# A change to a kernel

A Trainium2 kernel in raw Bass. Each change is traced through the code before it is run; then its result is given, and at the end why.

## The inputs

From the reference program:

~~~python
kernel_name = 'mk_adaln_attn_ffn_d2_seqx_r4_374d90'
~~~

The reference program's inputs, by name, type and shape:

~~~text
x: float32 [4, 512, 512]
fside_BxSxS_0: float32 [4, 512, 512]
cond_512: float32 [4, 128]
L0_cond_w: float32 [512]
L0_cond_u: float32 [512]
L0_attn_in_proj_w: float32 [2368, 512]
L0_attn_conv_w: float32 [1280, 4]
L0_attn_dt_bias: float32 [64]
L0_attn_A_log: float32 [64]
L0_attn_D: float32 [64]
L0_attn_norm_w: float32 [1024]
L0_attn_out_proj_w: float32 [512, 1024]
L0_cond2_w: float32 [512]
L0_cond2_u: float32 [512]
L0_ffn_w1: float32 [2048, 512]
L0_ffn_w2: float32 [512, 2048]
L1_cond_w: float32 [512]
L1_cond_u: float32 [512]
L1_attn_Wq: float32 [512, 2048]
L1_attn_Wk: float32 [512, 512]
L1_attn_Wv: float32 [512, 512]
L1_attn_Wo: float32 [2048, 512]
L1_cond2_w: float32 [512]
L1_cond2_u: float32 [512]
L1_ffn_W: float32 [512, 512]
L1_ffn_ln_w: float32 [512]
L1_ffn_ln_b: float32 [512]
~~~

## The kernel

This version passes the check below. Parts that the changes do not touch are left out, as marked.

~~~python
from contextlib import ExitStack
import numpy as np
import concourse.bass as bass
from concourse import mybir
F32 = mybir.dt.float32
BF16 = mybir.dt.bfloat16
ALU = mybir.AluOpType
ACT = mybir.ActivationFunctionType
AX = mybir.AxisListType
P = 128
B, S, C = 4, 512, 512
CT = C // P
TT = S // P
HID, STATE, HEADS, CONV, CHUNK = 1024, 128, 64, 4, 64
HP = HID // HEADS
HT = HID // P
HPT = P // HP
NCH = S // CHUNK
INNER = 4 * C
QH, KVH, HD = 32, 8, 64
QT = QH * HD // P
ROUND = 12582912.0
BIG = 1.0e30
EXP_LN = "natural_log_exp_and_others"
def apart(eng, k):
    eng.sem_inc(k.apart[eng.engine], 1)
class Link:
    def __init__(self, eng, sem, per, start):
        self.eng, self.sem, self.per, self.start, self.n = eng, sem, per, start, 0
    def __call__(self, ins):
        self.n += 1
        ins.then_inc(self.sem, 1)
        self.eng.wait_ge(self.sem, self.start + self.n)
    def close(self):
        assert self.n == self.per, (self.sem, self.n, self.per)
class Cond:
    def __init__(self, nc, work, cin, setup, which):
        self.nc, self.setup, self.which, self.cin = nc, setup, which, cin
        self.slots = r = work.shape[1] // 9
        self.f, self.ek, self.e, self.ekv, self.ve, self.nf, self.nb, self.df, self.db = (
            work[:, r * i:r * i + r, :] for i in range(9))
        self.past = B * (which - setup.first)
        (self.x_landed, self.clamped, self.exps, self.products, self.scanned, self.sums, self.den_ready, self.inverse,
         self.sigmoid, self.ready, self.order, self.ln_done, *self.f_landed) = setup.cond_sems
    def sync(self, sp, b, x_dram, f_dram):
        n = b + self.past
        sp.dma_start(self.cin[:, :, :], x_dram[b, :, :].rearrange("(j p) t -> p j t", p=P)).then_inc(self.x_landed, 16)
        for j in range(CT):
            if j >= self.slots:
                sp.wait_ge(self.products, n * 12 + 3 * (j - self.slots + 1))
                apart(sp, self.setup)
                sp.wait_ge(self.clamped, n * 8 + 2 * (j - self.slots + 1))
                apart(sp, self.setup)
            sp.dma_start(self.f[:, j % self.slots, :], f_dram[b, j * P:(j + 1) * P, :]).then_inc(self.f_landed[j % 2], 16)
    def scalar(self, act, b):
        nc, n = self.nc, b + self.past
        act.wait_ge(self.x_landed, n * 16 + 16)
        nc.scalar.activation(self.cin[:, :, :], self.cin[:, :, :], ACT.Sigmoid).then_inc(self.sigmoid, 1)
        nc.scalar.preload_act_table_set(EXP_LN)
        def exps(j):
            q = j % self.slots
            act.wait_ge(self.clamped, n * 8 + 2 * j + 2)
            nc.scalar.activation(self.ek[:, q, :], self.ek[:, q, :], ACT.Exp).then_inc(self.exps, 1)
            yield
            nc.scalar.activation(self.e[:, q, :], self.e[:, q, :], ACT.Exp).then_inc(self.exps, 1)
            yield
        def inverse(j):
            q = j % self.slots
            act.wait_ge(self.den_ready, n * 4 + j + 1)
            nc.scalar.activation(self.df[:, q, :], self.df[:, q, :], ACT.Ln).then_inc(self.ln_done, 1)
            yield
            act.wait_ge(self.ln_done, n * 4 + j + 1)
            nc.scalar.activation(self.df[:, q, :], self.df[:, q, :], ACT.Exp, scale=-1.0).then_inc(self.inverse, 1)
            yield
        lag = self.slots - 1
        for j in range(CT + lag):
            if j < CT:
                yield from exps(j)
            if j >= lag:
                yield from inverse(j - lag)
    def gpsimd(self, pool, b):
        nc, n = self.nc, b + self.past
        def products(j):
            q = j % self.slots
            pool.wait_ge(self.exps, n * 8 + 2 * j + 2)
            pool.wait_ge(self.f_landed[j % 2], n * 32 + 16 * (j // 2) + 16)
            nc.gpsimd.tensor_tensor(self.ekv[:, q, :], self.ek[:, q, :], self.f[:, q, :], ALU.mult).then_inc(self.products, 1)
            yield
            nc.gpsimd.tensor_tensor(self.e[:, q, :], self.e[:, q, :], self.ek[:, q, :], ALU.subtract).then_inc(self.products, 1)
            yield
            pool.wait_ge(self.products, n * 12 + 3 * j + 2)
            nc.gpsimd.tensor_tensor(self.ve[:, q, :], self.e[:, q, :], self.f[:, q, :], ALU.mult).then_inc(self.products, 1)
            yield
        def sums(j):
            q = j % self.slots
            pool.wait_ge(self.scanned, n * 16 + 4 * j + 4)
            nc.gpsimd.tensor_tensor(self.db[:, q, :], self.db[:, q, :], self.e[:, q, :], ALU.add).then_inc(self.sums, 1)
            yield
            nc.gpsimd.tensor_tensor(self.nb[:, q, :], self.nb[:, q, :], self.ve[:, q, :], ALU.add).then_inc(self.sums, 1)
            yield
        lag = self.slots - 1
        for j in range(CT + lag):
            if j < CT:
                yield from products(j)
            if j >= lag:
                yield from sums(j - lag)
    def vector(self, v, b):
        nc, setup, w, n = self.nc, self.setup, self.which, b + self.past
        one = bass.ds(b, 1) if not isinstance(b, int) else slice(b, b + 1)
        def clamp(j):
            q = j % self.slots
            v.wait_ge(self.f_landed[j % 2], n * 32 + 16 * (j // 2) + 16)
            if j >= self.slots:
                v.wait_ge(self.sums, n * 8 + 2 * (j - self.slots) + 2)
            nc.vector.tensor_scalar(self.ek[:, q, :], self.f[:, q, :], 30.0, None, ALU.min).then_inc(self.clamped, 1)
            nc.vector.tensor_scalar(self.e[:, q, :], self.f[:, q, :], setup.u[:, w, j:j + 1], 30.0, ALU.add, ALU.min).then_inc(self.clamped, 1)
        def finish(j):
            q = j % self.slots
            v.wait_ge(self.inverse, n * 4 + j + 1)
            nc.vector.scalar_tensor_tensor(out=self.nf[:, q, :], in0=self.nf[:, q, :], scalar=setup.gain[:, one],
                                           in1=self.df[:, q, :], op0=ALU.mult, op1=ALU.mult).then_inc(self.order, 1)
            yield
            v.wait_ge(self.order, n * 12 + 3 * j + 3)
            v.wait_ge(self.sigmoid, n + 1)
            nc.vector.tensor_tensor(self.cin[:, j, :], self.nf[:, q, :], self.cin[:, j, :], ALU.mult).then_inc(self.ready, 1)
            yield
        def scan(j, out, x, back):
            q = j % self.slots
            decay = setup.decay[:, w, j, one].broadcast_to([P, S])
            way = slice(None, None, -1) if back else slice(None)
            nc.vector.tensor_tensor_scan(out[:, q, way], decay, x[:, q, way], 0.0, ALU.mult, ALU.add).then_inc(self.scanned, 1)
        def sums(j):
            q = j % self.slots
            v.wait_ge(self.sums, n * 8 + 2 * j + 2)
            v.wait_ge(self.scanned, n * 16 + 4 * j + 4)
            nc.vector.tensor_tensor(self.df[:, q, :], self.df[:, q, :], self.db[:, q, :], ALU.add).then_inc(self.order, 1)
            yield
            nc.vector.tensor_tensor(self.nf[:, q, :], self.nf[:, q, :], self.nb[:, q, :], ALU.add).then_inc(self.order, 1)
            v.wait_ge(self.order, n * 12 + 3 * j + 2)
            nc.vector.tensor_scalar(self.df[:, q, :], self.df[:, q, :], 1e-8, None, ALU.max).then_inc(self.den_ready, 1)
            yield
        def middle(j):
            v.wait_ge(self.exps, n * 8 + 2 * j + 2)
            scan(j, self.db, self.ek, True)
            yield
            v.wait_ge(self.products, n * 12 + 3 * j + 3)
            scan(j, self.nb, self.ekv, True)
            yield
            scan(j, self.df, self.ek, False)
            yield
            scan(j, self.nf, self.ekv, False)
            yield
            yield from sums(j)
        if self.slots == 1:
            for j in range(CT):
                clamp(j)
                yield
                yield from middle(j)
                yield from finish(j)
        else:
            for j in range(CT + 2):
                if j < CT:
                    clamp(j)
                    yield
                if j >= 2:
                    yield from finish(j - 2)
                if 1 <= j <= CT:
                    yield from middle(j - 1)
def whole(part):
    for _ in part:
        pass
def passes(eng, body):
    with eng.Fori(0, B - 1) as b:
        body(b, True)
    body(B - 1, False)
class Consts:
    pass
def setup_phase(nc, ctx, a):
    k = Consts()
    k.apart = {e.engine: ctx.enter_context(nc.semaphore(f"apart_{n}"))
               for n, e in (("sync", nc.sync), ("tensor", nc.tensor), ("gpsimd", nc.gpsimd))}
    k.cond_sems = [ctx.enter_context(nc.semaphore(f"cond_{n}")) for n in (
        "x_landed clamped exps products scanned sums den_ready inverse sigmoid ready order ln_done f_landed0 f_landed1").split()]
    k.ident = ctx.enter_context(nc.sbuf_tensor("ident", [P, P], F32))
    k.identb = ctx.enter_context(nc.sbuf_tensor("identb", [P, P], BF16))
    k.ones = ctx.enter_context(nc.sbuf_tensor("ones", [P, P], F32))
    k.u = ctx.enter_context(nc.sbuf_tensor("u", [P, 4, CT], F32))
    k.decay = ctx.enter_context(nc.sbuf_tensor("decay", [P, 4, CT, B], F32))
    k.gain = ctx.enter_context(nc.sbuf_tensor("gain", [P, B], F32))
    with ExitStack() as c:
        w = c.enter_context(nc.sbuf_tensor("w", [P, 4 * CT], F32))
        cond = c.enter_context(nc.sbuf_tensor("condT", [P, B], F32))
        tf = c.enter_context(nc.sbuf_tensor("tf", [P, B], F32))
        half = c.enter_context(nc.sbuf_tensor("half", [P, B], F32))
        ps = c.enter_context(nc.psum_tensor("tf_ps", [P, B], F32))
        landed, ones, summed, sig, dec, done, first = (c.enter_context(nc.semaphore(f"setup_{n}"))
                                                for n in ("landed", "ones", "summed", "sig", "dec", "done", "first"))
        with nc.Block() as block:
            @block.sync
            def _(sp):
                sp.dma_start(w[:, :], a["wT"]).then_inc(landed, 16)
                sp.dma_start(k.u[:, :, :], a["uT"]).then_inc(landed, 16)
                sp.dma_start(cond[:, :], a["condT"]).then_inc(landed, 16)
                sp.dma_start(k.ident[:, :], a["ident"]).then_inc(landed, 16)
                sp.dma_start(k.identb[:, :], a["identb"]).then_inc(landed, 16)
            @block.tensor
            def _(pe):
                pe.wait_ge(landed, 80)
                pe.wait_ge(ones, 1)
                nc.tensor.matmul(ps[:, :], k.ones[:, :], cond[:, :], start=True, stop=True).then_inc(summed, 1)
            @block.scalar
            def _(act):
                act.wait_ge(landed, 80)
                nc.scalar.activation(w[:, :], w[:, :], ACT.Exp).then_inc(dec, 1)
                act.wait_ge(dec, 1)
                nc.scalar.activation(w[:, :], w[:, :], ACT.Exp, scale=-1.0).then_inc(dec, 1)
                act.wait_ge(summed, 1)
                nc.scalar.activation(tf[:, :], ps[:, :], ACT.Sigmoid).then_inc(sig, 1)
            @block.vector
            def _(v):
                nc.vector.memset(k.ones[:, :], 1.0).then_inc(ones, 1)
                v.wait_ge(sig, 1)
                nc.vector.tensor_scalar(k.gain[:, :], tf[:, :], 0.2, 0.8, ALU.mult, ALU.add).then_inc(first, 1)
                nc.vector.tensor_scalar(half[:, :], tf[:, :], 0.5, 0.5, ALU.mult, ALU.add).then_inc(first, 1)
                v.wait_ge(first, 2)
                v.wait_ge(dec, 2)
                nc.vector.tensor_tensor(k.decay[:, :, :, :].rearrange("p w j b -> p (w j) b"),
                                        w[:, :].unsqueeze(2).broadcast_to([P, 4 * CT, B]),
                                        half[:, :].unsqueeze(1).broadcast_to([P, 4 * CT, B]), ALU.mult).then_inc(done, 1)
                v.wait_ge(done, 1)
    return k
def mamba_phase(nc, a, k, x_in, x_out):
    with ExitStack() as c:
        def sb(n, shape, dt=F32):
            return c.enter_context(nc.sbuf_tensor("m_" + n, shape, dt))
        def sem(n):
            return c.enter_context(nc.semaphore("m_" + n))
        win = sb("win", [P, CT, 2 * HID + 2 * STATE + HEADS])
        wout = sb("wout", [P, HT, C])
        convw = sb("convw", [P, 10, CONV])
        dvec = sb("dvec", [P, HT])
        normw = sb("normw", [P, HT])
        dtb = sb("dtb", [HEADS, 2])
        aneg = sb("aneg", [HEADS, 1])
        reset = sb("reset", [HEADS, S])
        expand = sb("expand", [P, HT, P])
        sel = sb("sel", [P, HEADS], BF16)
        selmask = sb("selmask", [P, HEADS, CHUNK], BF16)
        ind = sb("ind", [3 * NCH, TT, P], BF16)
        i64 = sb("i64", [HEADS, HEADS])
        cin = sb("cin", [P, CT, S])
        xc = sb("xc", [P, 10, S])
        xeo = sb("xeo", [P, 2, 2, TT, P])
        y = sb("y", [P, HT, S])
        xdec = y[:, :, :].rearrange("p m (t e) -> p (m t) e", t=TT)
        btok = sb("btok", [P, TT, 2, STATE])
        rows = sb("rows", [3 * NCH, HEADS * CHUNK], BF16)
        work = sb("work", [P, 18, S])
        prev = work[:, 0:14, :].rearrange("p (n h) e -> p n (h e)", h=2)
        dt_v, dt_e, dt_u, dt_l, dt_t, dA, dAc, dd = (work[0:HEADS, i, :] for i in range(8))
        r1, r2 = work[0:HEADS, 8, :], work[0:HEADS, 9, :]
        dtd = sb("dtd", [P, S])
        dtt = sb("dtt", [P, TT, P])
        eacc = sb("eacc", [P, S])
        parts = sb("parts", [HEADS, 3, S], BF16)
        neg12 = sb("neg12", [P, S], BF16)
        neg3i = sb("neg3i", [P, S], BF16)
        cdd = work[0:HEADS, 10, :].rearrange("p (n h) -> p n h", n=NCH)
        cd = sb("cd", [P, NCH, HEADS])
        cd8 = sb("cd8", [HEADS, NCH])
        cbs = sb("cbs", [P, TT, CHUNK])
        xpad = sb("xpad", [P, 2, CONV - 1 + S])
        acc = sb("acc", [P, 2, S])
        lmat = sb("lmat", [P, 3, HPT, CHUNK])
        ex = sb("ex", [P, 2, S])
        t1 = sb("t1", [P, S])
        yt = sb("yt", [P, S])
        rinv = ex[:, 0, :]
        eps = sb("eps", [P, 1])
        xres = xpad[:, :, CONV - 1:]
        bank = [c.enter_context(nc.psum_tensor(f"m_bank{i}", [P, 512], F32)) for i in range(8)]
        scratch = a["scratch"]
        cond = Cond(nc, work, cin, k, 0)
        weights = sem("weights")
        pe_in, pe_bt, pe_dt, pe_xt1, pe_cb, pe_cd, pe_st, pe_xt2, pe_yo, pe_ex, pe_seg, pe_yd, pe_ssq, pe_out = (
            sem("pe_" + n) for n in "in bt dt xt1 cb cd st xt2 yo ex seg yd ssq out".split())
        pe_z = sem("pe_z")
        act_evac, act_silu, act_dt, act_exp, act_ex, act_sq, act_rinv, act_zs, act_w, act_neg = (
            sem("act_" + n) for n in "evac silu dt exp ex sq rinv zs w neg".split())
        dv_conv, dv_taps, dv_bt, dv_dtt, dv_xdec, dv_cb, dv_cd, dv_st, dv_xeo, dv_m, dv_y, dv_res, dv_order, dv_init = (
            sem("dv_" + n) for n in "conv taps bt dtt xdec cb cd st xeo m y res order init".split())
        dv_yorder, dv_parts, dv_cdsb, dv_restmp = (sem("dv_" + n) for n in "yorder parts cdsb restmp".split())
        pool_st, pool_res = sem("pool_st"), sem("pool_res")
        pool_init = sem("pool_init")
        scr_out, scr_in = sem("scr_out"), sem("scr_in")
        res_in = [sem("res_in0"), sem("res_in1")]
        stored = sem("stored")
        NORDER = 9
        block = c.enter_context(nc.Block())
        @block.sync
        def _(sp):
            for dst, src in ((win[:, :, :], a["winT"]), (wout[:, :, :], a["woutT"]), (convw[:, :, :], a["convw"]),
                             (dvec[:, :], a["dvec"]), (normw[:, :], a["normw"]), (dtb[:, :], a["dtb"]),
                             (reset[:, :], a["reset"]), (expand[:, :, :], a["expand"]), (sel[:, :], a["sel"]),
                             (selmask[:, :, :], a["selmask"]), (ind[:, :, :], a["ind"]), (i64[:, :], a["ident"][0:64, 0:64]),
                             (neg3i[64:128, :], a["i64rep"])):
                sp.dma_start(dst, src).then_inc(weights, 16)
            with sp.Fori(0, B) as b:
                sp.wait_ge(pe_z, b * HT)
                apart(sp, k)
                sp.wait_ge(pe_yo, b * HT)
                apart(sp, k)
                cond.sync(sp, b, x_in, a["fT"])
                sp.wait_ge(dv_parts, b * 7 + 5)
                apart(sp, k)
                sp.dma_start(scratch.rearrange("k h t -> h k t"), parts[:, :, :]).then_inc(scr_out, 16)
                sp.wait_ge(scr_out, b * 16 + 16)
                apart(sp, k)
                sp.wait_ge(pe_seg, b * 32)
                apart(sp, k)
                for i in range(3):
                    sp.dma_start(rows[i * NCH:(i + 1) * NCH, :].rearrange("c (h l) -> c h l", h=HEADS),
                                 scratch[i, :, :].rearrange("h (c l) -> c h l", c=NCH)).then_inc(scr_in, 16)
                sp.wait_ge(dv_conv, b * 10 + 10)
                apart(sp, k)
                for o in range(CT):
                    if o >= 2:
                        sp.wait_ge(dv_res, b * CT + o - 1)
                        apart(sp, k)
                        sp.wait_ge(stored, b * 64 + 16 * (o - 1))
                        apart(sp, k)
                    sp.dma_start(xres[:, o % 2, :], x_in[b, o * P:(o + 1) * P, :]).then_inc(res_in[o % 2], 16)
                    if o >= 1:
                        sp.wait_ge(dv_res, b * CT + o)
                        apart(sp, k)
                        sp.dma_start(x_out[b, (o - 1) * P:o * P, :], xres[:, (o - 1) % 2, :]).then_inc(stored, 16)
                sp.wait_ge(dv_res, b * CT + CT)
                apart(sp, k)
                sp.dma_start(x_out[b, (CT - 1) * P:CT * P, :], xres[:, (CT - 1) % 2, :]).then_inc(stored, 16)
                sp.wait_ge(stored, b * 64 + 64)
                apart(sp, k)
        @block.tensor
        def _(pe):
# ... lines 344 to 346 left out
            with pe.Fori(0, B) as b:
                def in_proj(n, first, width, out):
                    for i in range(CT):
                        if n < 11:
                            if n == 0:
                                pe.wait_ge(cond.ready, (b + cond.past) * CT + i + 1)
                        mm = nc.tensor.matmul(out[0:width, :], win[:, i, first:first + width], cin[:, i, :],
                                              start=(i == 0), stop=(i == CT - 1))
                    return mm
# ... lines 356 to 484 left out
                def silu(i):
                    act.wait_ge(dv_conv, b * 10 + i + 1)
                    nc.scalar.activation(xc[:, i, :], acc[:, i % 2, :], ACT.Silu).then_inc(act_silu, 1)
# ... lines 488 to 537 left out
        def _(pool):
            nc.gpsimd.memset(btok[:, :, :, :], 0.0).then_inc(pool_init, 1)
            nc.gpsimd.memset(xeo[:, :, :, :, :], 0.0).then_inc(pool_init, 1)
            nc.gpsimd.memset(eacc[:, :], 0.0).then_inc(pool_init, 1)
            with pool.Fori(0, B) as b:
                whole(cond.gpsimd(pool, b))
                pool.wait_ge(dv_cdsb, b + 1)
                for n in range(1, NCH - 1):
                    pool.wait_ge(dv_st, b * 14 + 2 * n)
                    nc.gpsimd.tensor_tensor(prev[:, n, :].rearrange("p (h e) -> p h e", h=HEADS),
                                            prev[:, n - 1, :].rearrange("p (h e) -> p h e", h=HEADS),
                                            cd[:, n, :].unsqueeze(2).broadcast_to([P, HEADS, HP]), ALU.mult).then_inc(pool_st, 1)
# ... lines 550 to 642 left out
                        n = m * TT + t
                        v.wait_ge(act_exp, b * 32 + n + 1)
                        nc.vector.tensor_tensor(lmat[:, n % 3, :, :], lmat[:, n % 3, :, :], cbs[:, t, :].unsqueeze(1).broadcast_to([P, HPT, CHUNK]),
                                                ALU.mult).then_inc(dv_m, 1)
                    v.wait_ge(act_ex, b * HT + m + 1)
                    v.wait_ge(pe_yo, b * HT + m + 1)
                    yl(nc.vector.tensor_tensor(t1[:, CHUNK:], bank[m % 2][:, CHUNK:], ex[:, m % 2, CHUNK:], ALU.mult))
                    v.wait_ge(pe_yd, b * 32 + (m + 1) * TT)
                    for q in range(2):
                        yl(nc.vector.tensor_tensor(yt[:, :].rearrange("p (t q l) -> p t q l", q=2, l=CHUNK)[:, :, q, :],
                                                   bank[5 + q][:, 0:TT * CHUNK].rearrange("p (t l) -> p t l", l=CHUNK),
                                                   t1[:, :].rearrange("p (t q l) -> p t q l", q=2, l=CHUNK)[:, :, q, :], ALU.add))
                    yl(nc.vector.scalar_tensor_tensor(out=yt[:, :], in0=xc[:, m, :], scalar=dvec[:, m:m + 1], in1=yt[:, :], op0=ALU.mult, op1=ALU.add))
                    v.wait_ge(act_zs, b * HT + m + 1)
                    nc.vector.tensor_tensor(y[:, m, :], y[:, m, :], yt[:, :], ALU.mult).then_inc(dv_y, 1)
                    v.wait_ge(dv_y, b * HT + m + 1)
                yl.close()
                rl = Link(v, dv_restmp, CT, b * CT)
                v.wait_ge(act_rinv, b * 2 + 2)
                for o in range(CT):
                    v.wait_ge(pe_out, b * CT + o + 1)
                    tmp = (yt[:, :], ex[:, 1, :])[o % 2]
                    rl(nc.vector.tensor_tensor(tmp, bank[o % 2][:, :], rinv, ALU.mult))
                    v.wait_ge(res_in[o % 2], b * 32 + 16 * (o // 2) + 16)
                    nc.vector.tensor_tensor(xres[:, o % 2, :], xres[:, o % 2, :], tmp, ALU.add).then_inc(dv_res, 1)
                rl.close()
def quantized_weight(nc, v, link, w, wq, scale, cols=2048):
    n = w.shape[1]
    for i in range(0, n, cols):
        part = w[:, i:i + cols]
        link(nc.vector.tensor_scalar(part, part, scale, ROUND, ALU.mult, ALU.add))
        link(nc.vector.tensor_scalar(part, part, ROUND + 1.0, ROUND - 1.0, ALU.min, ALU.max))
        link(nc.vector.tensor_scalar(wq[:, i:i + cols], part, ROUND, None, ALU.subtract))
def ffn0_phase(nc, a, k, x_in, x_out):
    with ExitStack() as c:
        def sb(n, shape, dt=F32):
            return c.enter_context(nc.sbuf_tensor("f_" + n, shape, dt))
        def sem(n):
            return c.enter_context(nc.semaphore("f_" + n))
        IT = INNER // P
        w = [sb("w1", [P, CT * INNER]), sb("w2", [P, IT * C])]
        w1q, w2q = sb("w1q", [P, CT, INNER], BF16), sb("w2q", [P, IT, C], BF16)
        wsc = sb("wsc", [P, 8])
        cin = sb("cin", [P, CT, S])
        work = sb("work", [P, 18, S])
        xr = sb("xr", [P, 2, C])
        xqt = sb("xqt", [P, 2, C], BF16)
        xq = sb("xq", [P, 2, CT, P], BF16)
        h = sb("h", [P, 2, INNER])
        hqt = sb("hqt", [P, 2, INNER], BF16)
        hq = sb("hq", [P, 2, IT, P], BF16)
        sc = sb("sc", [P, 2, 2, 10])
        halfpow = sb("halfpow", [P, 1])
        sqj = sb("sqj", [P, INNER], BF16)
        sqx = sb("sqx", [P, C], BF16)
        yo = sb("yo", [P, 2, C])
        xres = sb("xres", [P, CT, S])
        fb = [c.enter_context(nc.psum_tensor(f"f_bank{i}", [P, 512], F32)) for i in (0, 2, 3, 6, 7)]
        x_ps, m1_ps, m2_ps, o_ps = fb[0], fb[1:3], fb[3], fb[4]
        xq_ps = c.enter_context(nc.psum_tensor("f_xq_ps", [P, 1024], BF16))
        hq_ps = [c.enter_context(nc.psum_tensor(f"f_hq_ps{i}", [P, 1024], BF16)) for i in range(2)]
        cond = Cond(nc, work, cin, k, 1)
        w_landed, res_in, stored = sem("w_landed"), sem("res_in"), sem("stored")
        pe_sum, pe_x, pe_xq, pe_m1, pe_hq, pe_m2, pe_o = (sem("pe_" + n) for n in "sum x xq m1 hq m2 o".split())
        act_gelu, act_xq, act_y, act_first = (sem("act_" + n) for n in "gelu xq y first".split())
        pool_half = sem("pool_half")
        act_ss, pool_n, dv_ss, dv_scale = ([sem(n + "0"), sem(n + "1")] for n in ("act_ss", "pool_n", "dv_ss", "dv_scale"))
        dv_w, dv_wsum, dv_xq, dv_xt, dv_hq, dv_ht, dv_o, dv_order = (
            sem("dv_" + n) for n in "w wsum xq xt hq ht o order".split())
        block = c.enter_context(nc.Block())
        NW = 2 * (3 + 3 * 4)
        NQ = (1 + 5 + 2) * 2
        @block.sync
        def _(sp):
            sp.dma_start(w[0][:, :], a["w1T"].rearrange("p k n -> p (k n)")).then_inc(w_landed, 16)
            sp.dma_start(w[1][:, :], a["w2T"].rearrange("p k n -> p (k n)")).then_inc(w_landed, 16)
            with sp.Fori(0, B) as b:
                sp.wait_ge(pe_x, b * TT)
                apart(sp, k)
                cond.sync(sp, b, x_in, a["fT"])
                sp.dma_start(xres[:, :, :], x_in[b, :, :].rearrange("(j p) t -> p j t", p=P)).then_inc(res_in, 16)
                sp.wait_ge(dv_o, b * TT + TT)
                apart(sp, k)
                sp.dma_start(x_out[b, :, :].rearrange("(j p) t -> p j t", p=P), xres[:, :, :]).then_inc(stored, 16)
                sp.wait_ge(stored, b * 16 + 16)
                apart(sp, k)
        @block.tensor
        def _(pe):
            pe.wait_ge(dv_wsum, 2)
            nc.tensor.matmul(x_ps[:, 0:2], k.ones[:, :], wsc[:, 0:2], start=True, stop=True).then_inc(pe_sum, 1)
            pe.wait_ge(dv_w, NW)
            with pe.Fori(0, B) as b:
                def tokens(t):
                    if t == 0:
                        pe.wait_ge(cond.ready, (b + cond.past) * CT + CT)
                    pe.wait_ge(dv_xt, b * TT + t)
                    for j in range(CT):
                        mm = nc.tensor.transpose(x_ps[:, j * P:(j + 1) * P], cin[:, j, t * P:(t + 1) * P], k.ident[:, :])
                    mm.then_inc(pe_x, 1)
                def up(t):
# ... lines 743 to 773 left out
                def out(t):
                    pe.wait_ge(act_y, b * TT + t + 1)
                    pe.wait_ge(dv_o, b * TT + t)
                    for j in range(CT):
                        mm = nc.tensor.transpose(o_ps[:, j * P:(j + 1) * P], yo[:, t % 2, j * P:(j + 1) * P], k.ident[:, :])
                    mm.then_inc(pe_o, 1)
# ... lines 780 to 790 left out
        def _(act):
            with act.Fori(0, B) as b:
                whole(cond.scalar(act, b))
                def first(t):
                    q = t % 2
                    act.wait_ge(dv_xt, b * TT + t + 1)
                    nc.scalar.activation(sqx[:, :], xr[:, q, :], ACT.Square, accum_out=sc[:, q, 0, 0:1]).then_inc(act_ss[0], 1)
                    act.wait_ge(pe_xq, b * TT + t + 1)
                    nc.scalar.copy(xq[:, q, :, :].rearrange("p j e -> p (j e)"), xq_ps[:, 0:C]).then_inc(act_xq, 1)
                    act.wait_ge(dv_scale[0], b * TT + t + 1)
                    for o in range(4):
                        n = 4 * t + o
                        act.wait_ge(pe_m1, b * 16 + n + 1)
                        if o == 0 and t >= 2:
                            act.wait_ge(dv_hq, b * TT + t - 1)
                        nc.scalar.activation(h[:, q, o * 512:(o + 1) * 512], m1_ps[n % 2][:, :], ACT.Gelu, scale=sc[:, q, 0, 8:9]).then_inc(act_first, 1)
                    act.wait_ge(act_first, b * 16 + 4 * t + 4)
                    nc.scalar.activation(h[:, q, :], h[:, q, :], ACT.Gelu).then_inc(act_gelu, 1)
                    act.wait_ge(act_gelu, b * TT + t + 1)
                    nc.scalar.activation(sqj[:, :], h[:, q, :], ACT.Square, accum_out=sc[:, q, 1, 0:1]).then_inc(act_ss[1], 1)
                def last(t):
                    act.wait_ge(pe_m2, b * TT + t + 1)
                    act.wait_ge(dv_scale[1], b * TT + t + 1)
                    if t >= 2:
                        act.wait_ge(pe_o, b * TT + t - 1)
                    nc.scalar.activation(yo[:, t % 2, :], m2_ps[:, :], ACT.Copy, scale=sc[:, t % 2, 1, 8:9]).then_inc(act_y, 1)
                first(0)
                for t in range(TT):
                    if t + 1 < TT:
                        first(t + 1)
                    last(t)
        @block.gpsimd
        def _(pool):
            nc.gpsimd.memset(halfpow[:, :], 0.5).then_inc(pool_half, 1)
            pool.wait_ge(pool_half, 1)
            with pool.Fori(0, B) as b:
                whole(cond.gpsimd(pool, b))
                def norm(t, i):
                    pool.wait_ge(dv_ss[i], b * TT + t + 1)
                    nc.gpsimd.tensor_tensor(sc[:, t % 2, i, 2:3], sc[:, t % 2, i, 1:2], halfpow[:, :], ALU.pow).then_inc(pool_n[i], 1)
                norm(0, 0)
                for t in range(TT):
                    if t + 1 < TT:
                        norm(t + 1, 0)
                    norm(t, 1)
# ... lines 836 to 867 left out
                def first(t):
                    v.wait_ge(pe_x, b * TT + t + 1)
                    nc.vector.tensor_copy(xr[:, t % 2, :], x_ps[:, :]).then_inc(dv_xt, 1)
                    v.wait_ge(dv_xt, b * TT + t + 1)
                    quantize(t, 0, xr[:, t % 2, :], C, xr[:, t % 2, :], xqt[:, t % 2, :], dv_xq)
                def second(t):
                    q = t % 2
                    v.wait_ge(act_gelu, b * TT + t + 1)
                    quantize(t, 1, h[:, q, :], INNER, h[:, q, :], hqt[:, q, :], dv_hq)
                    for i in range(2):
                        v.wait_ge(pe_hq, b * 2 * TT + 2 * t + i + 1)
                        nc.vector.tensor_copy(hq[:, q, 8 * i:8 * i + 8, :].rearrange("p j e -> p (j e)"), hq_ps[i][:, :]).then_inc(dv_ht, 1)
                def last(t):
                    v.wait_ge(pe_o, b * TT + t + 1)
                    if t == 0:
                        v.wait_ge(res_in, b * 16 + 16)
                    nc.vector.tensor_tensor(xres[:, :, t * P:(t + 1) * P], xres[:, :, t * P:(t + 1) * P],
                                            o_ps[:, :].rearrange("p (j e) -> p j e", j=CT), ALU.add).then_inc(dv_o, 1)
                first(0)
                for t in range(TT):
                    if t + 1 < TT:
                        first(t + 1)
                    second(t)
                    if t:
                        last(t - 1)
                last(TT - 1)
                link.close()
def attn_phase(nc, a, k, x_in, x_out):
    with ExitStack() as c:
        def sb(n, shape, dt=F32):
            return c.enter_context(nc.sbuf_tensor("a_" + n, shape, dt))
        def sem(n):
            return c.enter_context(nc.semaphore("a_" + n))
        NP_ = 5
        LAG = 3
        NS = 2 * QT * TT
        wq, wk, wv, wo = sb("wq", [P, CT, QH * HD]), sb("wk", [P, CT, C]), sb("wv", [P, CT, C]), sb("wo", [P, QT, C])
        cos, sin = sb("cos", [P, S]), sb("sin", [P, S])
        causal = sb("causal", [P, P], BF16)
        cin = sb("cin", [P, CT, S])
        q = sb("q", [P, QT, S])
        keys = sb("keys", [P, KVH, S])
        values = sb("values", [P, TT, C])
        work = sb("work", [P, 8 + NP_, S])
        pt = [work[:, 0:4, :], work[:, 4:8, :]]
        probs = work[:, 8:8 + NP_, :]
        swapped = pt
        cwork = sb("cwork", [P, 9, S])
        kraw = cwork[:, 0:4, :]
        nmax = sb("nmax", [P, 8])
        total = sb("total", [P, 8])
        xres = sb("xres", [P, CT, S])
        bank = [c.enter_context(nc.psum_tensor(f"a_bank{i}", [P, 512], F32)) for i in range(8)]
        cond = Cond(nc, cwork, cin, k, 2)
        w_landed, res_in, stored = sem("w_landed"), sem("res_in"), sem("stored")
        big_landed = [sem(n + "_landed") for n in ("wk", "wv", "wq", "wo")]
        FIRST, TILE = 6, 29
        swap = [sem("swap0"), sem("swap1")]
        pe_qkv, pe_s, pe_t, pe_o, pe_out = (sem("pe_" + n) for n in "qkv s t o out".split())
        act_qkv, act_exp, act_o = (sem("act_" + n) for n in "qkv exp o".split())
        pool_rot, pool_p, pool_zero = (sem("pool_" + n) for n in "rot p zero".split())
        dv_cos, dv_rot, dv_k, dv_max, dv_inv, dv_pt, dv_res = (sem("dv_" + n) for n in "cos rot k max inv pt res".split())
        block = c.enter_context(nc.Block())
        @block.sync
        def _(sp):
            sp.dma_start(cos[:, :], a["cos"]).then_inc(w_landed, 16)
            sp.dma_start(sin[:, :], a["sin"]).then_inc(w_landed, 16)
            sp.dma_start(causal[:, :], a["causal"]).then_inc(w_landed, 16)
            cond.sync(sp, 0, x_in, a["fT"])
            def batch(b, ahead):
                for g in range(5):
                    sp.wait_ge(act_qkv, b * 24 + (4 if g == 0 else 8 + 4 * g))
                    apart(sp, k)
                    if g >= 2:
                        sp.wait_ge(dv_rot, b * QT + 4 * (g - 2))
                        apart(sp, k)
                        sp.wait_ge(dv_k, b * 8 + 8)
                        apart(sp, k)
                    src = kraw if g == 0 else q[:, 4 * g - 4:4 * g, :]
                    for i in range(4):
                        j = i ^ 1
                        sp.dma_start(swapped[g % 2][32 * i:32 * i + 32, :, :], src[32 * j:32 * j + 32, :, :]).then_inc(swap[g % 2], 16)
                sp.wait_ge(stored, b * 16)
                apart(sp, k)
                sp.dma_start(xres[:, :, :], x_in[b, :, :].rearrange("(j p) t -> p j t", p=P)).then_inc(res_in, 16)
                if ahead:
                    sp.wait_ge(pe_qkv, b * 24 + 24)
                    apart(sp, k)
                    sp.wait_ge(dv_k, b * 8 + 8)
                    apart(sp, k)
                    cond.sync(sp, b + 1, x_in, a["fT"])
                sp.wait_ge(dv_res, b * CT + CT)
                apart(sp, k)
                sp.dma_start(x_out[b, :, :].rearrange("(j p) t -> p j t", p=P), xres[:, :, :]).then_inc(stored, 16)
            passes(sp, batch)
            sp.wait_ge(stored, B * 16)
        @block.tensor
        def _(pe):
            pe.wait_ge(w_landed, 3 * 16)
            pe.wait_ge(pool_zero, 1)
            def batch(b, ahead):
                for n in range(24):
# ... lines 970 to 977 left out
                    for i in range(CT):
                        if n < 4:
                            ops = wk[:, i, n * P:(n + 1) * P], cin[:, i, :]
                        elif n < 8:
                            ops = cin[:, i, (n - 4) * P:(n - 3) * P], wv[:, i, :]
                        else:
                            ops = wq[:, i, (n - 8) * P:(n - 7) * P], cin[:, i, :]
                        mm = nc.tensor.matmul(out, *ops, start=(i == 0), stop=(i == CT - 1))
                    mm.then_inc(pe_qkv, 1)
# ... lines 987 to 1036 left out
        def _(act):
            first = cond.scalar(act, 0)
            for n, (dst, src) in enumerate(((wk[:, :, :], a["wk"]), (wv[:, :, :], a["wv"]), (wq[:, :, :], a["wq"]), (wo[:, :, :], a["wo"]))):
                next(first)
                next(first)
                act.dma_start(dst, src).then_inc(big_landed[n], 16)
            whole(first)
            def batch(b, ahead):
                later = cond.scalar(act, b + 1) if ahead else iter(())
                act.wait_ge(pe_out, b * CT)
                for n in range(24):
                    act.wait_ge(pe_qkv, b * 24 + n + 1)
                    src = bank[6 + n % 2][:, :]
                    if n < 4:
                        ins = nc.scalar.copy(kraw[:, n, :], src)
                    elif n < 8:
                        ins = nc.scalar.copy(values[:, n - 4, :], src)
                    else:
                        ins = nc.scalar.mul(q[:, n - 8, :], src, HD ** -0.5)
                    ins.then_inc(act_qkv, 1)
                def copy_out(i):
                    act.wait_ge(pe_o, b * QT + i + 1)
                    nc.scalar.copy(q[:, i, :], bank[6 + i % 2][:, :]).then_inc(act_o, 1)
                for n in range(NS):
                    w = (n % TT + 1) * P
                    act.wait_ge(dv_max, b * NS + n + 1)
                    if n >= NP_:
                        act.wait_ge(pe_t, b * NS + n - NP_ + 1)
                    if n >= 8:
                        act.wait_ge(dv_inv, b * NS + n - 7)
                    nc.scalar.activation(probs[:, n % NP_, 0:w], bank[n % 3][:, 0:w], ACT.Exp, bias=nmax[:, n % 8:n % 8 + 1],
                                         accum_out=total[:, n % 8:n % 8 + 1]).then_inc(act_exp, 1)
                    if n % 8 == 7 and n >= 15:
                        copy_out(n // 8 - 1)
                    if n >= FIRST and (n - FIRST) % TILE in (3, 4, 23, 24):
                        next(later, None)
                copy_out(QT - 1)
                whole(later)
            passes(act, batch)
        @block.gpsimd
        def _(pool):
            nc.gpsimd.memset(keys[:, :, :], 0.0).then_inc(pool_zero, 1)
            whole(cond.gpsimd(pool, 0))
            pool.wait_ge(w_landed, 3 * 16)
            def batch(b, ahead):
                later = cond.gpsimd(pool, b + 1) if ahead else iter(())
                for g in range(5):
                    for i in range(4):
                        pool.wait_ge(swap[g % 2], b * (192, 128)[g % 2] + 64 * (g // 2) + 64)
                        nc.gpsimd.tensor_tensor(swapped[g % 2][:, i, :], swapped[g % 2][:, i, :], sin[:, :], ALU.mult).then_inc(pool_rot, 1)
                for n in range(NS):
                    w = (n % TT + 1) * P
                    pool.wait_ge(dv_inv, b * NS + n + 1)
                    apart(pool, k)
                    nc.gpsimd.tensor_scalar(probs[:, n % NP_, 0:w], probs[:, n % NP_, 0:w], total[:, n % 8:n % 8 + 1], 1.0,
                                            ALU.mult, ALU.mult).then_inc(pool_p, 1)
                    if n >= FIRST and (n - FIRST) % TILE in (6, 8, 10, 17, 19):
                        next(later, None)
                whole(later)
            passes(pool, batch)
        @block.vector
        def _(v):
            whole(cond.vector(v, 0))
            v.wait_ge(w_landed, 3 * 16)
            v.wait_ge(pool_zero, 1)
            def batch(b, ahead):
                later = cond.vector(v, b + 1) if ahead else iter(())
                for g in range(5):
                    v.wait_ge(swap[g % 2], b * (192, 128)[g % 2] + 64 * (g // 2) + 64)
                    for i in range(4):
                        n = 4 * g + i
                        src = kraw[:, i, :] if g == 0 else q[:, n - 4, :]
                        nc.vector.tensor_tensor(src, src, cos[:, :], ALU.mult).then_inc(dv_cos, 1)
                        v.wait_ge(pool_rot, b * 20 + n + 1)
                        v.wait_ge(dv_cos, b * 20 + n + 1)
                        if g == 0:
                            for h in range(2):
                                r = slice(64 * h, 64 * h + 64)
                                nc.vector.tensor_tensor(keys[r, 2 * i + h, :], kraw[r, i, :], swapped[0][r, i, :], ALU.add).then_inc(dv_k, 1)
                        else:
                            nc.vector.tensor_tensor(src, src, swapped[g % 2][:, i, :], ALU.add).then_inc(dv_rot, 1)
                def largest(n):
                    w = (n % TT + 1) * P
                    v.wait_ge(pe_s, b * NS + n + 1)
                    nc.vector.tensor_reduce(nmax[:, n % 8:n % 8 + 1], bank[n % 3][:, 0:w], AX.X, ALU.max, negate=True).then_inc(dv_max, 1)
                def inverse(n):
                    v.wait_ge(act_exp, b * NS + n + 1)
                    nc.vector.reciprocal(total[:, n % 8:n % 8 + 1], total[:, n % 8:n % 8 + 1]).then_inc(dv_inv, 1)
                def place(n):
                    u, t = n // TT, n % TT
                    v.wait_ge(pe_t, b * NS + n + 1)
                    if u >= 2 and t == 0:
                        v.wait_ge(pe_o, b * QT + u // 2)
                    nc.vector.tensor_copy(pt[u % 2][:, 0:t + 1, t * P:(t + 1) * P],
                                          bank[3 + n % 3][:, 0:(t + 1) * P].rearrange("p (j e) -> p j e", e=P)).then_inc(dv_pt, 1)
                for n in range(NS + LAG):
                    if n < NS:
                        largest(n)
                    if 0 <= n - 1 < NS:
                        inverse(n - 1)
                    if n >= LAG:
                        place(n - LAG)
                    if n >= FIRST and (n - FIRST) % TILE in (0, 9, 12, 13, 14, 21, 22, 27, 28):
                        next(later, None)
                whole(later)
                for o in range(CT):
                    v.wait_ge(pe_out, b * CT + o + 1)
                    if o == 0:
                        v.wait_ge(res_in, b * 16 + 16)
                    nc.vector.tensor_tensor(xres[:, o, :], xres[:, o, :], bank[o % 2][:, :], ALU.add).then_inc(dv_res, 1)
            passes(v, batch)
def ffn1_phase(nc, a, k, x_in, x_out):
    with ExitStack() as c:
        def sb(n, shape, dt=F32):
            return c.enter_context(nc.sbuf_tensor("l_" + n, shape, dt))
        def sem(n):
            return c.enter_context(nc.semaphore("l_" + n))
        w = sb("w", [P, CT, C])
        ln = sb("ln", [P, 2, CT])
        wsc = sb("wsc", [P, 4])
        mean_of = sb("mean_of", [P, P])
        eps = sb("eps", [P, 1])
        cin = sb("cin", [P, CT, S])
        work = sb("work", [P, 18, S])
        sq = sb("sq", [P, CT, S])
        rstd = sb("rstd", [P, S])
        xres = sb("xres", [P, CT, S])
        bank = [c.enter_context(nc.psum_tensor(f"l_bank{i}", [P, 512], F32)) for i in range(6)]
        cond = Cond(nc, work, cin, k, 3)
        w_landed, res_in, stored = sem("w_landed"), sem("res_in"), sem("stored")
        pe_sum, pe_mean, pe_var, pe_out = (sem("pe_" + n) for n in "sum mean var out".split())
        act_sq, act_rstd, act_xn = (sem("act_" + n) for n in "sq rstd xn".split())
        dv_w, dv_wsum, dv_xc, dv_xn, dv_res, dv_const = (sem("dv_" + n) for n in "w wsum xc xn res const".split())
        block = c.enter_context(nc.Block())
        NW = 2 + 3
        @block.sync
        def _(sp):
            sp.dma_start(w[:, :, :], a["wf"]).then_inc(w_landed, 16)
            sp.dma_start(ln[:, 0, :], a["lnw"]).then_inc(w_landed, 16)
            sp.dma_start(ln[:, 1, :], a["lnb"]).then_inc(w_landed, 16)
            with sp.Fori(0, B) as b:
                sp.wait_ge(pe_out, b * CT)
                apart(sp, k)
                cond.sync(sp, b, x_in, a["fT"])
                sp.dma_start(xres[:, :, :], x_in[b, :, :].rearrange("(j p) t -> p j t", p=P)).then_inc(res_in, 16)
                sp.wait_ge(dv_res, b * CT + CT)
                apart(sp, k)
                sp.dma_start(x_out[b, :, :].rearrange("(j p) t -> p j t", p=P), xres[:, :, :]).then_inc(stored, 16)
                sp.wait_ge(stored, b * 16 + 16)
                apart(sp, k)
        @block.tensor
        def _(pe):
            pe.wait_ge(dv_wsum, 1)
            nc.tensor.matmul(bank[0][:, 0:1], k.ones[:, :], wsc[:, 0:1], start=True, stop=True).then_inc(pe_sum, 1)
            pe.wait_ge(dv_w, NW)
            pe.wait_ge(dv_const, 2)
            with pe.Fori(0, B) as b:
                pe.wait_ge(dv_xc, b * CT)
                for j in range(CT):
                    pe.wait_ge(cond.ready, (b + cond.past) * CT + j + 1)
                    mm = nc.tensor.matmul(bank[0][:, :], mean_of[:, :], cin[:, j, :], start=(j == 0), stop=(j == CT - 1))
                mm.then_inc(pe_mean, 1)
                for j in range(CT):
                    pe.wait_ge(act_sq, b * CT + j + 1)
                    mm = nc.tensor.matmul(bank[1][:, :], mean_of[:, :], sq[:, j, :], start=(j == 0), stop=(j == CT - 1))
                mm.then_inc(pe_var, 1)
                pe.wait_ge(act_xn, b * CT + CT)
                pe.wait_ge(dv_res, b * CT)
                for o in range(CT):
                    for j in range(CT):
                        mm = nc.tensor.matmul(bank[2 + o][:, :], w[:, j, o * P:(o + 1) * P], cin[:, j, :], start=(j == 0), stop=(j == CT - 1))
                    mm.then_inc(pe_out, 1)
        @block.scalar
        def _(act):
            act.wait_ge(w_landed, 48)
            act.wait_ge(dv_const, 2)
            with act.Fori(0, B) as b:
                whole(cond.scalar(act, b))
                for j in range(CT):
                    act.wait_ge(dv_xc, b * CT + j + 1)
                    nc.scalar.activation(sq[:, j, :], cin[:, j, :], ACT.Square).then_inc(act_sq, 1)
                act.wait_ge(pe_var, b + 1)
                nc.scalar.activation(rstd[:, :], bank[1][:, :], ACT.Ln, bias=eps[:, 0:1]).then_inc(act_rstd, 1)
                act.wait_ge(act_rstd, b * 2 + 1)
                nc.scalar.activation(rstd[:, :], rstd[:, :], ACT.Exp, scale=-0.5).then_inc(act_rstd, 1)
                for j in range(CT):
                    act.wait_ge(dv_xn, b * CT + j + 1)
                    nc.scalar.activation(cin[:, j, :], cin[:, j, :], ACT.Identity, scale=ln[:, 0, j:j + 1], bias=ln[:, 1, j:j + 1]).then_inc(act_xn, 1)
        @block.gpsimd
        def _(pool):
            with pool.Fori(0, B) as b:
                whole(cond.gpsimd(pool, b))
        @block.vector
        def _(v):
            nc.vector.memset(mean_of[:, :], 1.0 / C).then_inc(dv_const, 1)
            nc.vector.memset(eps[:, :], 1e-5).then_inc(dv_const, 1)
            v.wait_ge(w_landed, 48)
            flat = w[:, :, :].rearrange("p k n -> p (k n)")
            nc.vector.tensor_reduce(wsc[:, 0:1], flat, AX.X, ALU.add, apply_absolute_value=True).then_inc(dv_wsum, 1)
            wl = Link(v, dv_w, NW, 0)
            v.wait_ge(pe_sum, 1)
            wl(nc.vector.tensor_scalar(wsc[:, 1:2], bank[0][:, 0:1], 1.0 / (C * C), None, ALU.mult))
            wl(nc.vector.reciprocal(wsc[:, 2:3], wsc[:, 1:2]))
            quantized_weight(nc, v, wl, flat, flat, wsc[:, 2:3])
            wl.close()
            with v.Fori(0, B) as b:
                whole(cond.vector(v, b))
                v.wait_ge(pe_mean, b + 1)
                for j in range(CT):
                    v.wait_ge(cond.ready, (b + cond.past) * CT + j + 1)
                    nc.vector.tensor_tensor(cin[:, j, :], cin[:, j, :], bank[0][:, :], ALU.subtract).then_inc(dv_xc, 1)
                v.wait_ge(act_rstd, b * 2 + 2)
                for j in range(CT):
                    nc.vector.tensor_tensor(cin[:, j, :], cin[:, j, :], rstd[:, :], ALU.mult).then_inc(dv_xn, 1)
                v.wait_ge(res_in, b * 16 + 16)
                for o in range(CT):
                    v.wait_ge(pe_out, b * CT + o + 1)
                    nc.vector.tensor_tensor(xres[:, o, :], xres[:, o, :], bank[2 + o][:, :], ALU.add).then_inc(dv_res, 1)
def build(nc, a, out, last=4, first=0):
    with ExitStack() as ctx:
        k = setup_phase(nc, ctx, a)
        k.first = first
        x = a["xT"]
        for n in range(first, last):
            nxt = out if n == last - 1 else nc.dram_tensor(f"resid{n}", (B, C, S), F32, kind="Internal").ap()
            (mamba_phase, ffn0_phase, attn_phase, ffn1_phase)[n](nc, a, k, x, nxt)
            x = nxt
def tiles(w):
    return np.ascontiguousarray(w.reshape(-1, P, w.shape[1]).transpose(1, 0, 2))
def columns(v):
    return np.ascontiguousarray(v.reshape(-1, P).T)
def constants():
# ... lines 1269 to 1289 left out
    return {
        "ident": i128, "identb": i128.astype(bf), "reset": reset, "expand": expand,
        "sel": np.concatenate([i64, i64]).astype(bf), "selmask": selmask.astype(bf),
        "ind": ind.reshape(3 * NCH, TT, P).astype(bf), "i64rep": np.tile(i64, (1, S // 64)).astype(bf),
        "cos": np.tile(cos, (4, 1)), "sin": np.concatenate([-sin, sin, -sin, sin]), "causal": causal.astype(bf),
# ... lines 1295 to 1313 left out
def kernel(**inputs):
    import concourse.bacc as bacc
    from concourse.bass_utils import run_bass_kernel_spmd as run
    nc = bacc.Bacc("TRN2", target_bir_lowering=False, num_devices=1)
    arrays = laid_out(inputs)
    a = {n: nc.dram_tensor("in_" + n, v.shape, mybir.dt.from_np(v.dtype), kind="ExternalInput").ap() for n, v in arrays.items()}
    a["scratch"] = nc.dram_tensor("dA_parts", (3, HEADS, S), BF16, kind="Internal").ap()
    out = nc.dram_tensor("out_xT", (B, C, S), F32, kind="ExternalOutput").ap()
# ... lines 1322 to 1325 left out
~~~

## The check

Each version is built for the chip and then run in the instruction-level simulator with its race detector on. The run must end, and the outputs must be finite and agree with the reference within bounds. A version can fail by a data race, a semaphore race, a deadlock, NaN or inf, wrong values, a read of memory that it has not written, or a refusal by the build. The simulator fills memory that was never written with NaN and refuses most reads of bytes that still belong to an earlier tile.

## Change 1, to the kernel above

~~~diff
--- before.py
+++ after.py
@@ -36,9 +36,9 @@
 class Cond:
     def __init__(self, nc, work, cin, setup, which):
         self.nc, self.setup, self.which, self.cin = nc, setup, which, cin
-        self.slots = r = work.shape[1] // 9
-        self.f, self.ek, self.e, self.ekv, self.ve, self.nf, self.nb, self.df, self.db = (
-            work[:, r * i:r * i + r, :] for i in range(9))
+        self.slots = r = work.shape[1] // 6
+        self.f, self.ek, self.e, self.ekv, self.nb, self.db = (work[:, r * i:r * i + r, :] for i in range(6))
+        self.ve, self.df, self.nf = self.f, self.ek, self.ekv
         self.past = B * (which - setup.first)
         (self.x_landed, self.clamped, self.exps, self.products, self.scanned, self.sums, self.den_ready, self.inverse,
          self.sigmoid, self.ready, self.order, self.ln_done, *self.f_landed) = setup.cond_sems
@@ -47,9 +47,7 @@
         sp.dma_start(self.cin[:, :, :], x_dram[b, :, :].rearrange("(j p) t -> p j t", p=P)).then_inc(self.x_landed, 16)
         for j in range(CT):
             if j >= self.slots:
-                sp.wait_ge(self.products, n * 12 + 3 * (j - self.slots + 1))
-                apart(sp, self.setup)
-                sp.wait_ge(self.clamped, n * 8 + 2 * (j - self.slots + 1))
+                sp.wait_ge(self.sums, n * 8 + 2 * (j - self.slots + 1))
                 apart(sp, self.setup)
             sp.dma_start(self.f[:, j % self.slots, :], f_dram[b, j * P:(j + 1) * P, :]).then_inc(self.f_landed[j % 2], 16)
     def scalar(self, act, b):
@@ -146,8 +144,10 @@
             v.wait_ge(self.products, n * 12 + 3 * j + 3)
             scan(j, self.nb, self.ekv, True)
             yield
+            v.wait_ge(self.scanned, n * 16 + 4 * j + 1)
             scan(j, self.df, self.ek, False)
             yield
+            v.wait_ge(self.scanned, n * 16 + 4 * j + 2)
             scan(j, self.nf, self.ekv, False)
             yield
             yield from sums(j)
@@ -280,7 +280,7 @@
         xres = xpad[:, :, CONV - 1:]
         bank = [c.enter_context(nc.psum_tensor(f"m_bank{i}", [P, 512], F32)) for i in range(8)]
         scratch = a["scratch"]
-        cond = Cond(nc, work, cin, k, 0)
+        cond = Cond(nc, work[:, 0:12, :], cin, k, 0)
         weights = sem("weights")
         pe_in, pe_bt, pe_dt, pe_xt1, pe_cb, pe_cd, pe_st, pe_xt2, pe_yo, pe_ex, pe_seg, pe_yd, pe_ssq, pe_out = (
             sem("pe_" + n) for n in "in bt dt xt1 cb cd st xt2 yo ex seg yd ssq out".split())
@@ -296,6 +296,7 @@
         res_in = [sem("res_in0"), sem("res_in1")]
         stored = sem("stored")
         NORDER = 9
+        print("left", nc.sbuf_bytes_remaining)
         block = c.enter_context(nc.Block())
         @block.sync
         def _(sp):
@@ -684,7 +685,7 @@
         w1q, w2q = sb("w1q", [P, CT, INNER], BF16), sb("w2q", [P, IT, C], BF16)
         wsc = sb("wsc", [P, 8])
         cin = sb("cin", [P, CT, S])
-        work = sb("work", [P, 18, S])
+        work = sb("work", [P, 12, S])
         xr = sb("xr", [P, 2, C])
         xqt = sb("xqt", [P, 2, C], BF16)
         xq = sb("xq", [P, 2, CT, P], BF16)
@@ -912,7 +913,7 @@
         pt = [work[:, 0:4, :], work[:, 4:8, :]]
         probs = work[:, 8:8 + NP_, :]
         swapped = pt
-        cwork = sb("cwork", [P, 9, S])
+        cwork = sb("cwork", [P, 6, S])
         kraw = cwork[:, 0:4, :]
         nmax = sb("nmax", [P, 8])
         total = sb("total", [P, 8])
@@ -1157,7 +1158,7 @@
         mean_of = sb("mean_of", [P, P])
         eps = sb("eps", [P, 1])
         cin = sb("cin", [P, CT, S])
-        work = sb("work", [P, 18, S])
+        work = sb("work", [P, 12, S])
         sq = sb("sq", [P, CT, S])
         rstd = sb("rstd", [P, S])
         xres = sb("xres", [P, CT, S])
~~~

### Trace

1. The hunks, in order.
 - `Cond.__init__`: slots become `work.shape[1] // 6`; six regions f, ek, e, ekv, nb, db; three aliases, `self.ve, self.df, self.nf = self.f, self.ek, self.ekv`.
 - `Cond.sync`: the waits on `products` and `clamped` for j >= slots go; one wait on `sums` replaces them.
 - `middle`: two waits on `scanned`, before the df scan and before the nf scan.
 - Mamba: `Cond` takes `work[:, 0:12, :]`; a `print` of `nc.sbuf_bytes_remaining`.
 - ffn0 and ffn1: `work` goes from 18 to 12 rows. Attention: `cwork` goes from 9 to 6.

2. Slots. Mamba, ffn0 and ffn1 give 12 // 6 = 2, attention gives 6 // 6 = 1. Before: 18 // 9 = 2 and 9 // 9 = 1. The counts are unchanged, so lags and loop branches are as before. Region rows for two slots: f 0-1, ek/df 2-3, e 4-5, ekv/nf 6-7, nb 8-9, db 10-11. All lie inside 12 rows. Space shrinks everywhere except mamba, where it stays.

3. Does `ve` written over f hurt a reader of f? The write is `tensor_tensor(self.ve, self.e, self.f, mult)` on GpSimd, after `products >= n*12+3j+2`, so the ekv product, which reads f, has completed. The clamps read f on VectorE; GpSimd waited `exps >= n*8+2j+2`, and each exps pair waited `clamped >= n*8+2j+2`. Both clamps are done. The in-place product has equal input and output patterns. Closed by those two waits.

4. Does the f DMA come too early for ve? For j = 2, n = 0 it waits `sums >= 2*(2-2+1) = 2`. The second add of `sums(0)` is `nb += ve`, the last reader of row f[0]. j = 3 waits for 4, which is ve of j = 1. The dropped waits follow from this one: sums follows products in GpSimd's chain, and products follow exps, which follow clamped. For the first slots of the next batch, the surrounding phase waits on matmuls that follow `ready`, and ready follows sums. That reuse is ordered.

5. Forward scans in place. `scan(j, self.df, self.ek, False)` now writes the row it reads. Other readers of ek(j): the backward db scan, covered by `scanned >= n*16+4j+1`; the ekv product and the subtraction on GpSimd, covered by `products >= n*12+3j+3` just before the nb scan. `scan(j, self.nf, self.ekv, False)` overwrites ekv; the nb scan read it and `scanned >= n*16+4j+2` closes that. Within j alone the aliases hold.

6. Across j: who rewrites row ek[q] while it is df of an earlier j? The writer is `clamp(j)`: `tensor_scalar(self.ek[:, q, :], self.f[:, q, :], 30.0, ...)`. Its waits are `f_landed[j % 2]` and, for j >= slots, `sums >= n*8+2*(j-slots)+2`. The later uses of df(j-slots) are the VectorE sum with db, the max, the ACT Ln and Exp in `inverse`, and the read in `finish`.

7. One slot (attention). The vector order is clamp(j), middle(j), finish(j), clamp(j+1). finish(j) waits `inverse`, multiplies nf by df, then waits `order >= n*12+3j+3`. So df is finished with before clamp(j+1) writes ek. For ekv/nf: GpSimd's next product follows exps, which follow the clamps, issued after the `ready` multiply on the same VectorE queue. That last link rests on queue order across different semaphores; ScalarE and VectorE queues are strict FIFO in the Trainium skill's PSUM page, though completion is not stated there. It is a weaker point, but attention is not the first phase.

8. Two slots (mamba, the first phase). The vector loop is `for j in range(CT + 2)`: clamp(j) if j < 4, then finish(j - 2) if j >= 2, then middle(j - 1) if 1 <= j <= 4. By hand for n = 0:
 - j = 0: clamp(0).
 - j = 1: clamp(1), middle(0), which ends with df[0] = max(df + db, 1e-8), den_ready = 1.
 - j = 2: clamp(2), finish(0), middle(1).
 - j = 3: clamp(3), finish(1), middle(2).
 - j = 4: finish(2), middle(3). j = 5: finish(3).

9. So clamp(2) is issued before finish(0), and q = 0 for both. clamp(2) writes ek[0], which is df[0], row 2. Before the change ek and df were separate rows, so this order was harmless. Is there a wait inside clamp(2) that holds it until finish(0) has read df? It waits `f_landed[0] >= 32` and `sums >= 2`. The f DMA behind the first itself waits only `sums >= 2`. sums(0) on GpSimd needs `scanned >= 4` alone. Nothing there mentions `inverse` or `order`, and finish(0) comes later in the same queue, so no wait could do so without blocking.

10. What ACT does meanwhile: with lag 1 its order is exps(0), exps(1), inverse(0), exps(2). inverse(0) waits `den_ready >= 1` and runs Ln and then Exp in place on df[0]. clamp(2) on VectorE writes the same row after `sums >= 2`. No semaphore leads from inverse(0) to clamp(2), nor from clamp(2) to inverse(0). Two engines write row 2 unordered: a data race on every schedule, in the happens-before sense.

11. A second conflict: after inverse(0), exps(2) runs `activation(self.ek[:, 0, :], ..., Exp)` once `clamped >= 6`, while finish(0) on VectorE waits only `inverse >= 1` and reads df[0]. ACT's write and VectorE's read are unordered too. Likewise GpSimd's products(2) writes ekv[0] = nf[0] after `exps >= 6` with no wait on finish(0), which still reads and writes nf[0]. The same pattern returns with j = 3 in slot 1.

12. Values: finish(0) would in any case multiply by a clamped or exponentiated f instead of 1/df, since clamp(2) precedes it in VectorE's order. So wrong values stand behind the race. No deadlock appears: finish(0) waits inverse 1, which depends on den_ready from middle(0), already issued.

13. Remaining places. `kraw = cwork[:, 0:4, :]` now covers f, ek/df, e, ekv/nf; the K projections contract over all four cin tiles, and each ready follows its nf read; the exact waits at lines 970-977 are left out. The next f load waits `dv_k >= b*8+8`. In mamba the `work` rows also serve dt and prev, with lifetimes after cond, as before. The `print` names an attribute that no printed line confirms; it bears on nothing else.

14. Weighing: the unordered write of row 2 by VectorE's clamp(2) and ACT's inverse(0), in the first batch of the first phase, is certain, and the detector should meet it before any output is compared. The wrong values come second. The forecast is a data race in the mamba phase.

Verdict before the run: it fails with a data race (chance of passing: 3 in 100).

### Result

The version failed with a data race.

~~~text
RaceCondition: Single-core race (core 0)
WRITE(m_work) without proper synchronization with prior op WRITE(m_work) which is Activation instruction #11, but this WRITE is only synchronized with Activation instructions through #9.
Prior Instruction I-1523 : ACT Activation wait:S[cond_ln_done]>=R[Activation_tmp_1518] out=[dt.float32@m_work_set+1024:[[9216, 128], [1, 512]]] in=[dt.float32@m_work_set+1024:[[9216, 128], [1, 512]], 0, -1, 0] func=ActivationFunctionType.Exp  update:S[cond_inverse]++1
Current Instruction I-2146 : DVE TensorScalarPtr wait:S[cond_sums]>=R[DVE_tmp_2108] out=[dt.float32@m_work_set+1024:[[9216, 128], [1, 512]]] in=[dt.float32@m_work_set:[[9216, 128], [1, 512]], 30] op0=AluOpType.min reverse0=False op1=AluOpType.bypass reverse1=False apply_transpose=False is_tensor_scalar_addr=False is_scalar_tensor_tensor=False is_tensor_tensor_scan=False negate_second_output=False  update:S[cond_clamped]++1
~~~

## Trying a fix

Steps 9 and 10 found it: m_work offset 1024 is row 2, `ek[0]`/`df[0]`. Activation #11 is the Exp of `inverse(0)`; the TensorScalarPtr with 30 is `clamp(2)`, ordered only through Activation #9. The same reordering mends step 11's pairs; waiting on `ready` covers step 7's link.

~~~diff
--- before.py
+++ after.py
@@ -110,5 +110,5 @@
             v.wait_ge(self.f_landed[j % 2], n * 32 + 16 * (j // 2) + 16)
             if j >= self.slots:
-                v.wait_ge(self.sums, n * 8 + 2 * (j - self.slots) + 2)
+                v.wait_ge(self.ready, n * CT + j - self.slots + 1)
             nc.vector.tensor_scalar(self.ek[:, q, :], self.f[:, q, :], 30.0, None, ALU.min).then_inc(self.clamped, 1)
             nc.vector.tensor_scalar(self.e[:, q, :], self.f[:, q, :], setup.u[:, w, j:j + 1], 30.0, ALU.add, ALU.min).then_inc(self.clamped, 1)
@@ -160,9 +160,9 @@
         else:
             for j in range(CT + 2):
+                if j >= 2:
+                    yield from finish(j - 2)
                 if j < CT:
                     clamp(j)
                     yield
-                if j >= 2:
-                    yield from finish(j - 2)
                 if 1 <= j <= CT:
                     yield from middle(j - 1)
~~~

`finish(j - 2)` now waits for the inverse and precedes `clamp(j)`, which waits for its `ready` multiply; exps and products of j inherit that. `ready` also implies the dropped `sums` wait. No cycle appears: `inverse(0)` follows `exps(1)`, whose clamp is issued already, and `clamp(2)` still precedes `middle(1)`. Counts and space stay. The remaining risk is a lifetime in left-out lines of mamba or attention, where the rows of `work` and `cwork` are reused. Chance of passing: 85 in 100.

The patched version passed the check.

The run confirms that the patched lines pass together; nothing was run on a chip. The reordering cures the fault: the inverse and both uses in `finish(j - 2)` come before the slot is rewritten. No run tested alone the `ready` wait that replaces the `sums` wait; it could also stand in `products`. Given up is the issue of `clamp(j)` ahead of the wait for `inverse(j - 2)`. The forecast's remaining risk rested on left-out lines.

## Why change 1 failed

The rule that decides the case: a write to a row must be ordered after the last use of its earlier value, on every engine that uses it. It comes from the code and the message. Before the change df and nf had rows of their own.

A chip would be harmed (not run). The Trainium skill's DVE page calls the queue in-order; `clamp(2)` therefore comes after the max of `middle(0)` and before `finish(0)`, and two tenants share live bytes.

The trace in hindsight. The forecast was right, by the true cause; steps 9 and 10 decided it.

Step 9's "needs `scanned >= 4` alone" is false: `products(1)`, with `exps >= 4`, precedes `sums(0)` on GpSimd. Step 12's "in any case multiply by a clamped or exponentiated f" is false: a clamp landing before Ln gives 1 over the clamped f where that is positive, and one that lands after Exp has read an element and before Exp writes it can leave 1/df there.

Step 11's two further conflicts are real in the code; the patched version orders both.

The first run settles that the `print` in step 13 builds. Step 4's next-batch claim for mamba, and what step 13 says of the K projections and of the lifetimes of mamba's `work` rows, rested partly on left-out lines.

To carry over. When two buffers of a software-pipelined slot are merged into one, list the last uses of the old value, reads and writes, on every engine, and check that each next writer of that slot is ordered after them; where a use and the writer stand in one queue, the use must come first. A wait that guarded the other buffer's reuse, here `sums`, does not by itself do this.
